# A change to a kernel

A Trainium2 kernel in Tile. Each change is traced through the code before it is run; then its result is given, and at the end why.

## The kernel

This version passes the check below. Parts that the changes do not touch are left out, as marked.

~~~python
from contextlib import ExitStack
from itertools import chain
# ... lines 3 to 9 stand in the diff
BF16 = mybir.dt.bfloat16
F8 = mybir.dt.float8e4
AF = mybir.ActivationFunctionType
OP = mybir.AluOpType
AX = mybir.AxisListType
PSUM = bass.MemoryType.PSUM
P = 128
D = 512
KD = D // P
EPS = 1e-5
ALPHA = 0.2
KEEP = 64.0
NO = -128.0
RANGE = 32.0
STEP = 2.0 ** 68
@with_exitstack
def kernel_body(
    ctx: ExitStack,
    tc: tile.TileContext,
    x, adj,
    l0_w_nb, l0_b_nb, l0_w_line, l0_b_line,
    l1_w_self, l1_b_self, l1_w_nb, l1_b_nb, l1_w_comb, l1_b_comb,
    l2_w, l2_a,
    l3_w1, l3_a1, l3_wo, l3_ao, l3_lin1_w, l3_lin1_b, l3_lin2_w, l3_lin2_b,
    out,
):
    nc = tc.nc
    N = x.shape[0]
    NT = -(-N // P)
    FULL = N // P
    H, HO = l2_w.shape[0], l2_w.shape[2]
    HC = HO + 1
    FF = l3_lin1_w.shape[1]
    KF = FF // P
    def rows(t):
        return min(P, N - t * P)
    def bcast(vec, n):
        return bass.AP(tensor=vec.tensor, offset=vec.offset, ap=[[0, P], [1, n]])
    const = ctx.enter_context(tc.tile_pool(name="const", bufs=1))
    big = ctx.enter_context(tc.tile_pool(name="big", bufs=1))
    dram = ctx.enter_context(tc.tile_pool(name="dram", bufs=1, space=bass.MemoryType.DRAM))
    ident = const.tile([P, P], F32, name="ident")
    make_identity(nc, ident)
    identb = const.tile([P, P], BF16, name="identb")
    nc.vector.tensor_copy(identb, ident)
    G = 8
    ones = const.tile([P, P], F32, name="ones")
    nc.vector.memset(ones, 1.0)
    half = const.tile([P, 1], F32, name="half")
    nc.vector.memset(half, -0.5)
    iso = const.tile([P, NT], F32, name="iso")
# ... lines 61 to 68 stand in the diff
    nc.gpsimd.memset(maskT[:, NT - 1, :], 0.0)
    nc.gpsimd.memset(maskT[:, :, N:], 0.0)
    r0_dram = dram.tile([N, D], F32, name="r0_dram")
    x1_dram = dram.tile([N, D], F32, name="x1_dram")
    z1_dram = dram.tile([N, D], F32, name="z1_dram")
    x2_dram = dram.tile([N, D], F32, name="x2_dram")
    x3_dram = dram.tile([N, D], F32, name="x3_dram")
    o_dram = [dram.tile([N, D], F32, name=f"o_dram{i}") for i in range(2)]
    behind = []
    def pe(ins):
        for i in ins.ins if isinstance(ins.ins, tuple) else (ins.ins,):
            if behind:
                tc.add_manual_dep(i, behind[0], mybir.DependencyInfo(
                    mybir.DependencyClass.NoSync, mybir.DependencyReason.DATA), reason="order")
            behind[:] = [i.name]
    def as_it_comes(ins):
        return ins
    def layer_norm(pool, y, n, dst):
        st = pool.tile([P, 6], F32, name="ln_st")
        nc.vector.bn_stats(st[:n], y)
        mv = pool.tile([P, 2], F32, name="ln_mv")
        nc.vector.bn_aggr(mv[:n], st[:n])
        rs = pool.tile([P, 1], F32, name="ln_rs")
        nc.vector.tensor_scalar(rs[:n], mv[:n, 1:2], EPS, None, op0=OP.add)
        nc.gpsimd.tensor_tensor(rs[:n], rs[:n], half[:n], OP.pow)
        nc.vector.tensor_scalar(dst, y, mv[:n, 0:1], rs[:n], op0=OP.subtract, op1=OP.mult)
    def transposed(pool, psum, src, n, name, order=as_it_comes):
        ps = psum.tile([P, KD, P], F32, name="ps_tr")
        for k in range(KD):
            order(nc.tensor.transpose(ps[:, k, :n], src[:, k * P:(k + 1) * P], ident[:n, :n]))
# ... lines 99 to 107 stand in the diff
                pe(nc.tensor.transpose(ps[:, ko, :], wr[:, ko * P:(ko + 1) * P], ident))
            nc.vector.tensor_copy(dst[:, :, ki * P:(ki + 1) * P], ps)
    fast = ctx.enter_context(ExitStack())
    ahead = fast.enter_context(tc.tile_pool(name="ahead", bufs=2))
    def weight_tile():
        return ahead.tile([P, KD, 2, D // 2 + H], F32, name="w", bufs=1)
    def weight():
        return weight_tile().rearrange("p k a c -> p (k a c)")[:, :KD * D].rearrange("p (k c) -> p k c", k=KD)
    def early(first, n, make):
        made = {}
        def get(i, **how):
            for j in range(len(made), min(i + first + 1, n)):
                made[j] = make(j, **how)
            return made[i]
        return get
    def load_weight(dst, src, queue):
        queue.dma_start(dst, src.rearrange("(k p) c -> p k c", p=P))
    def fetched(src, t, n, pool=ahead, name="rows", bufs=None):
        x_ = pool.tile([P, D], F32, name=name, bufs=bufs or (3 if pool is ahead else None))
        nc.sync.dma_start(x_[:n], src[t * P:t * P + n, :])
        return x_[:n]
    def head_weights(dst, src, k):
        return dst.rearrange("p (h o) -> p h o", h=H), src[:, k * P:(k + 1) * P, :].rearrange("h p o -> p h o")
    def one_weight(dst, src, k):
        return dst, src[k * P:(k + 1) * P, :]
    def head_vectors(a):
        return [bass.AP(tensor=a.tensor, offset=a.offset + i * HO, ap=[[0, P], [2 * HO, H], [1, HO]]) for i in range(2)]
    def one_vector(a):
        return [bass.AP(tensor=a.tensor, offset=a.offset + i * D, ap=[[0, P], [D, 1], [1, D]]) for i in range(2)]
    atts = ((l2_w, head_weights, head_vectors(l2_a), H), (l3_w1, head_weights, head_vectors(l3_a1), H),
# ... lines 138 to 150 stand in the diff
        nc.gpsimd.memset(yH[:, NT - 1, :].bitcast(F32), 0.0)
        nc.gpsimd.memset(yL[:, NT - 1, :].bitcast(F32), 0.0)
        ps_tr = phase.enter_context(tc.tile_pool(name="ps_tr", bufs=2, space=PSUM))
        ps_mm = phase.enter_context(tc.tile_pool(name="ps_mm", bufs=1, space=PSUM))
        ps_a = phase.enter_context(tc.tile_pool(name="ps_a", bufs=4, space=PSUM))
        sums = lambda dtype=F32, shape=(P, D): ps_a.tile(list(shape), dtype, name="acc", tag="acc")
        sm = phase.enter_context(tc.tile_pool(name="l01", bufs=2))
        def bias(src):
            b = sm.tile([P, D], F32, name="bias", bufs=1)
            nc.scalar.dma_start(b, src)
            return b
        def keep_y(t, n, pm):
            nc.scalar.copy(yH[:n, t, :], pm[:n])
            return nc.vector.tensor_sub(yL[:n, t, :], pm[:n], yH[:n, t, :].bitcast(F32))
        def product(xT, n, w, which, order=as_it_comes):
            pm = ps_mm.tile([P, D], F32, name=f"pm{which}")
# ... lines 167 to 216 stand in the diff
                if t > 1:
                    lows[t] = keep_y(t, n, product(xTs(t), n, wnT, 0, order))
# ... lines 219 to 254 stand in the diff
                    r0 = fetched(r0_dram, t, n)
# ... lines 256 to 261 stand in the diff
                    yield
            wnb, wself = [], weight2
            acc = sm.tile([P, D], F32, name="u")
            bias1 = sm.tile([P, D], F32, name="bias1", bufs=1)
            def weights1():
                spare = st.tile([P, KD, D], F32, name="spare", tag="spare")
                first = weight()
                nc.sync.dma_start(bias1, bcast(l1_b_comb, D))
                for i, (w_in, b_in, wc, dst) in enumerate(((l1_w_self, l1_b_self, first, wself),
                                                           (l1_w_nb, l1_b_nb, spare, None))):
                    bc = sm.tile([P, KD], F32, name="bc")
                    with nc.allow_non_contiguous_dma(reason="512 numbers, once"):
                        nc.sync.dma_start(bc, b_in.rearrange("(k p) -> p k", p=P))
                    load_weight(wc, l1_w_comb[i * D:(i + 1) * D, :], nc.sync)
                    if i == 0:
                        yield
                    if dst is None:
                        dst = weight()
                        wnb.append(dst)
                    for m in range(KD):
                        xT = transposed(ahead, ps_tr, fetched(w_in, m, P), P, "xT")
                        yield
                        nc.scalar.copy(dst[:, m, :], product(xT, P, wc, 1))
                        if i == 0 and m == 0:
                            nc.vector.tensor_scalar(acc, wc[:, 0, :], bc[:, 0:1], None, op0=OP.mult)
                        else:
                            nc.vector.scalar_tensor_tensor(acc, wc[:, m, :], bc[:, m:m + 1], acc,
                                                           op0=OP.mult, op1=OP.add)
                        yield
                pm = ps_mm.tile([P, D], F32, name="pm1")
                nc.tensor.matmul(pm, ones, acc, start=True, stop=True)
                nc.vector.tensor_add(bias1, pm, bias1)
                yield
            def vectors():
                spare = st.tile([P, KD, D], F32, name="spare", tag="spare")
                steps = [(layer, i, k) for layer in range(len(atts)) for i in range(2) for k in range(KD)]
                def load(s):
                    layer, i, k = steps[s]
                    w_src, w_view, a_srcs, heads = atts[layer]
                    ab, wr = spare[:, s // KD % 2, :], spare[:, 2 + s % 2, :]
                    if k == 0:
                        nc.sync.dma_start(ab.rearrange("p (h o) -> p h o", h=heads), a_srcs[i])
                    nc.sync.dma_start(*w_view(wr, w_src, k))
                    return ab, wr
                nxt = load(0)
                yield
                for s, (layer, i, k) in enumerate(steps):
                    (ab, wr), nxt = nxt, load(s + 1) if s + 1 < len(steps) else None
                    heads = atts[layer][3]
                    nc.vector.tensor_mul(wr, wr, ab)
# ... lines 312 to 345 stand in the diff
            for t in range(NT):
# ... lines 347 to 352 stand in the diff
                u = sm.tile([P, D], F32, name="u")
                nc.vector.tensor_add(u[:n], pm[:n], bias1[:n])
                nc.gpsimd.dma_start(z1_dram[t * P:t * P + n, :], u[:n])
                next(todo, None)
        with ExitStack() as ph:
            st = ph.enter_context(tc.tile_pool(name="l1b", bufs=2))
            for t in range(NT):
                n = rows(t)
                x1 = fetched(x1_dram, t, n, st, "x1")
                z1 = fetched(z1_dram, t, n, st, "z1")
                pa = sums()
                for g0 in range(0, NT, G):
                    g1 = min(g0 + G, NT)
                    mf = st.tile([P, G, P], F32R, name="mf")
                    nc.scalar.copy(mf[:, :g1 - g0, :], maskT[:, g0:g1, t * P:(t + 1) * P])
                    for j in range(g0, g1):
                        for y in (yH, yL):
                            nc.tensor.matmul(pa, mf[:, j - g0, :], y[:, j, :],
                                             start=(j == 0 and y is yH), stop=(j == NT - 1 and y is yL))
                u = sm.tile([P, D], F32, name="u")
                nc.vector.scalar_tensor_tensor(u[:n], pa[:n], rdeg[:n, t:t + 1], z1, op0=OP.mult, op1=OP.add)
                nc.vector.scalar_tensor_tensor(u[:n], u[:n], 0.0, x1, op0=OP.max, op1=OP.add)
                layer_norm(sm, u[:n], n, u[:n])
                nc.gpsimd.dma_start(x2_dram[t * P:t * P + n, :], u[:n])
    late = fast.enter_context(tc.tile_pool(name="late", bufs=1))
    R2 = late.tile([P, NT, D], F32, name="R2")
    nc.gpsimd.memset(R2[:, NT - 1, :], 0.0)
    vcol = late.tile([P, NT + 2, H], F32, name="vcol")
    bcol = late.tile([P, NT, H], F32, name="bcol")
# ... lines 382 to 388 left out
    for g in range(4):
        rows_m = ident[:, 32 * g:32 * g + 3 * H].rearrange("p (h i) -> p h i", i=3)
        rows_c = ident[:, 32 * g:32 * g + 12].rearrange("p (k q i) -> p k q i", k=2, q=2)
        nc.vector.tensor_reduce(pick_m[:, g], rows_m, AX.X, OP.add)
        nc.vector.tensor_reduce(pick_c[:, g], rows_c, AX.X, OP.add)
# ... lines 394 to 398 left out
    nc.vector.tensor_scalar(rdeg, iso, 0.0, None, op0=OP.is_equal, op1=OP.add, accum_out=okc[:, 3:4])
    expected = float(P * NT * (3 * H + 1))
    def split(pool, dst, src):
        rest = pool.tile([P, NT, H], F32, name="rest", bufs=1)[:, :src.shape[1], :src.shape[2]]
        nc.vector.tensor_copy(dst[:, :, :, 0], src)
        nc.vector.tensor_sub(rest, src, dst[:, :, :, 0])
        nc.vector.tensor_copy(dst[:, :, :, 1], rest)
        nc.vector.tensor_sub(rest, rest, dst[:, :, :, 1])
        nc.vector.tensor_copy(dst[:, :, :, 2], rest)
    def project(name, source, layer, v_dram, cuts):
        w_src, w_view, _, heads = atts[layer]
        w = weight_tile()
        hh = max(heads // 2, 1)
        for k in range(KD):
            for a in range(2):
                src = (w_src[4 * a:4 * a + 4, k * P:(k + 1) * P, :].rearrange("h p o -> p h o") if heads > 1 else
                       w_src[k * P:(k + 1) * P, a * D // 2:(a + 1) * D // 2].rearrange("p (h o) -> p h o", h=1))
                nc.scalar.dma_start(w[:, k, a, :D // 2].rearrange("p (h o) -> p h o", h=hh), src)
        nc.gpsimd.tensor_copy(w[:, :, :, D // 2:D // 2 + heads], wa[:, layer, :, :, :heads])
        with ExitStack() as ph:
            sm = ph.enter_context(tc.tile_pool(name=f"{name}_s", bufs=2))
            ps_tr = ph.enter_context(tc.tile_pool(name=f"{name}_ptr", bufs=2, space=PSUM))
            ps_mm = ph.enter_context(tc.tile_pool(name=f"{name}_pmm", bufs=2, space=PSUM))
            ps_v = ph.enter_context(tc.tile_pool(name=f"{name}_pv", bufs=2, space=PSUM))
            width = max(z - a for a, z in cuts) * P
            xs = early(1, NT, lambda t: source(sm, t, rows(t)))
            xTs = early(0, NT, lambda t: transposed(ahead, ps_tr, xs(t), rows(t), "xT"))
            for t in range(NT):
                n = rows(t)
                xT = xTs(t)
                pm = [ps_mm.tile([P, D // 2 + H], F32, name=f"pm{a}") for a in range(2)]
                for k in range(KD):
                    for a in range(2):
                        nc.tensor.matmul(pm[a][:n, :D // 2 + heads], xT[:, k, :n], w[:, k, a, :D // 2 + heads],
                                         start=(k == 0), stop=(k == KD - 1))
# ... lines 434 to 436 left out
                nc.vector.tensor_copy(d, pm[1][:n, D // 2:D // 2 + heads])
                b = sm.tile([P, H], F32, name="b")
                nc.vector.tensor_scalar(b[:n, :heads], pm[0][:n, D // 2:D // 2 + heads], -RANGE, RANGE,
                                        op0=OP.max, op1=OP.min)
                nc.scalar.activation(ecol[:n, t, :heads], d, AF.Exp, scale=ALPHA)
                nc.scalar.activation(ucol[:n, t, :heads], d, AF.Exp, scale=1.0 - ALPHA)
                for a in range(2):
                    to, src = R2[:n, t, a * D // 2:(a + 1) * D // 2], pm[a][:n, :D // 2]
                    if heads > 1:
                        nc.vector.tensor_mul(to.rearrange("p (h o) -> p h o", h=hh),
                                             src.rearrange("p (h o) -> p h o", h=hh),
                                             ecol[:n, t, a * hh:(a + 1) * hh, None].to_broadcast([n, hh, HO]))
                    else:
                        nc.scalar.activation(to, src, AF.Copy, scale=ecol[:n, t, 0:1])
                if heads > 1:
                    nc.scalar.activation(vcol[:n, t, :], b[:n, :], AF.Exp, scale=ALPHA - 1.0)
                    nc.gpsimd.tensor_scalar(bcol[:n, t, :], ucol[:n, t, :], -STEP * (1.0 + 2.0 ** -22), None,
                                            op0=OP.mult)
                a, z = next(c for c in cuts if c[0] <= t < c[1])
                if t == a:
                    vrow = sm.tile([heads, width], F32, name="vrow", bufs=1)
                ps = ps_v.tile([P, P], F32, name="ps_v")
                nc.tensor.transpose(ps[:heads, :n], b[:n, :heads], ident[:n, :n])
                nc.scalar.activation(vrow[:, (t - a) * P:(t - a) * P + n], ps[:heads, :n], AF.Exp, scale=ALPHA - 1.0)
                if t == z - 1:
                    cols = slice(a * P, a * P + (z - 1 - a) * P + n)
                    nc.sync.dma_start(v_dram[:, cols], vrow[:, :cols.stop - cols.start])
                    if heads > 1:
# ... lines 465 to 467 left out
                        for k in range(2):
                            nc.vector.tensor_scalar(pairs_c[:, a:z, :, k, 6 * k:6 * k + 3], parts_m[:, a:z, k::2, :],
                                                    -1.0, None, op0=OP.mult)
# ... lines 471 to 477 left out
            nc.vector.tensor_scalar(sq, sq, RANGE * RANGE, None, op0=OP.is_le, op1=OP.add,
                                    accum_out=okc[:, layer:layer + 1])
    class Weights:
        def __init__(self, stack, name, blocks, v_dram):
            self.blocks, self.v_dram = blocks, v_dram
            self.W = max(self.width(b) for b in range(len(blocks)))
            self.pool = stack.enter_context(tc.tile_pool(name=f"{name}_att", bufs=2))
        def width(self, b):
            return sum(rows(t) for t in range(*self.blocks[b]))
        def load(self, b, h):
            c0, w = self.blocks[b][0] * P, self.width(b)
            v = self.pool.tile([P, self.W], F32, name="v_bc", bufs=3 if self.W > 512 else 2)
            nc.sync.dma_start(v[:, :w], self.v_dram[h, c0:c0 + w].partition_broadcast(P))
            return v
        def weights(self, b, h, j, v):
            c0, w = self.blocks[b][0] * P, self.width(b)
            e = self.pool.tile([P, self.W], F32, name="e", bufs=4)
            nc.vector.scalar_tensor_tensor(e[:, :w], v[:, :w], ucol[:, j, h:h + 1], maskT[:, j, c0:c0 + w],
                                           op0=OP.max, op1=OP.mult)
            return e
        def above(self, b, h, j, e):
            w = self.width(b)
            c = self.pool.tile([P, self.W], F8, name="c", bufs=11)
            nc.scalar.activation(c[:, :w], e[:, :w], AF.Sigmoid, bias=bcol[:, j, h:h + 1], scale=STEP, saturate=False)
            return c
    nb = 2
    cuts = [-((-NT * i) // nb) for i in range(nb + 1)]
    blocks = list(zip(cuts[:-1], cuts[1:]))
    def heads_attention(name, att, dst):
        with ExitStack() as ph:
            ps_o = ph.enter_context(tc.tile_pool(name=f"{name}_po", bufs=4, space=PSUM))
            ps_d = ph.enter_context(tc.tile_pool(name=f"{name}_pd", bufs=1, space=PSUM))
            ps_t = ph.enter_context(tc.tile_pool(name=f"{name}_pt", bufs=2, space=PSUM))
            sm = ph.enter_context(tc.tile_pool(name=f"{name}_sm", bufs=2))
# ... lines 512 to 519 left out
            def copied(p):
                dT = sm.tile([P, Q], F32, name="dT")
                nc.scalar.copy(dT, p[:, :Q])
                return dT
            def folded(dT, pick):
                m = pick.shape[1]
                ps = ps_t.tile([P, 512], F32, name="ps_t")
                for t in range(3):
                    pe(nc.tensor.matmul(ps[:, m * t:m * t + m], dT[:, t * P:(t + 1) * P], pick, start=True, stop=True))
                return ps[:, :3 * m].rearrange("p (t g c) -> p t g c", t=3, g=4)
            def masks(b, p):
                c00 = att.blocks[b][0] * P
                for j in range(NT):
                    for g, c0, c1 in groups(b):
                        pe(nc.tensor.matmul(p[32 * g:32 * g + 3 * H, :c1 - c0], parts_m[:, j].rearrange("p h i -> p (h i)"),
                                            maskT[:, j, c00 + c0:c00 + c1], start=(j == 0), stop=(j == NT - 1)))
                    if j % 4 == 3:
                        yield
                dT = copied(p)
                yield
                ps = folded(dT, pick_m.rearrange("p g h -> p (g h)"))
                yield
                nc.vector.tensor_copy(sums_m[b].rearrange("p (g t) h -> p t g h", g=4), ps)
            def divisors(b, p, pair):
                for j, hs, cs in pair:
                    for h, c in zip(hs, cs):
                        for g, c0, c1 in groups(b):
                            pe(nc.tensor.matmul(p[32 * g:32 * g + 12, :c1 - c0], parts_c[:, j, h, :], c[:, c0:c1],
                                                start=(j == 0 and h == hs[0]), stop=(j == NT - 1 and h == hs[1])))
            def finish(b, h0, p, pair, oT):
# ... lines 550 to 553 left out
                yield
                yield
                sums = folded(dT, pick_c.rearrange("p g k q -> p (g k q)")).rearrange("p t g (k q) -> p t g k q", k=2)
                yield
                full = min(t1, FULL) - t0
                rc = sm.tile([P, 12, 2], F32, name="rc")
                by = lambda x_: x_.rearrange("p (g t) k -> p t g k", g=4)
                def turned(a0):
                    ps = ps_t.tile([P, 512], F32, name="ps_t").rearrange("p (t c) -> p t c", c=P)
                    for t in range(a0, min(a0 + 4, nt)):
                        n = rows(t0 + t)
                        pe(nc.tensor.transpose(ps[:n, t - a0, :], oT[:, a0 // 4, (t - a0) * P:(t - a0) * P + n], ident))
                    return ps
                def divided(a0, ps):
                    a1 = min(a0 + 4, nt)
                    o = sm.tile([P, 4, P], F32, name="o", bufs=3)
                    for n, a, z in [(P, a0, min(a1, full)), (rows(NT - 1), max(a0, full), a1)]:
# ... lines 571 to 573 left out
                        nc.vector.tensor_mul(o[:n, a - a0:z - a0].rearrange("p t (k c) -> p t k c", k=2),
                                             ps[:n, a - a0:z - a0].rearrange("p t (k c) -> p t k c", k=2),
                                             rc[:n, a:z, :, None].to_broadcast([n, m, 2, HO]))
                        r0 = (t0 + a) * P
                        rows_ = dst[r0:r0 + (m - 1) * P + n, h0 * HO:(h0 + 2) * HO]
# ... lines 579 to 582 left out
                for a0 in range(0, nt, 4):
                    ps = turned(a0)
                    yield
                    if a0 == 0:
                        nc.vector.tensor_mul(by(rc), sums[:, :, :, :, 1], by(vcol[:, t0:t0 + 12, h0:h0 + 2]))
                        nc.vector.tensor_add(by(rc), by(rc), sums[:, :, :, :, 0])
                        nc.vector.tensor_add(rc, rc, sums_m[b][:, :, h0:h0 + 2])
                        nc.vector.tensor_scalar(rc, rc, 1e-30, None, op0=OP.max)
                        nc.vector.reciprocal(rc, rc)
                    divided(a0, ps)
                    yield
            sums_m = [sm.tile([P, 12, H], F32, name="sums_m") for b in range(len(att.blocks))]
            for _ in masks(0, pd[1]):
                pass
            todo = iter(())
            for r, (b, h0) in enumerate(runs):
                w = att.width(b)
                parts = [(c, min(c + 4 * P, w)) for c in range(0, w, 4 * P)]
                hs = (h0, h0 + 1)
                vs = [att.load(b, h) for h in hs]
                po = [ps_o.tile([P, 512], F32, name="po", tag="po") for _ in parts]
                pair = []
                for j in range(NT):
                    es = [att.weights(b, h, j, v) for h, v in zip(hs, vs)]
                    cs = [att.above(b, h, j, e) for h, e in zip(hs, es)]
                    for i, (c0, c1) in enumerate(parts):
                        for k, (h, e) in enumerate(zip(hs, es)):
                            pe(nc.tensor.matmul(po[i][HO * k:HO * k + HO, :c1 - c0], R2[:, j, h * HO:(h + 1) * HO],
                                                e[:, c0:c1], start=(j == 0), stop=(j == NT - 1)))
# ... lines 612 to 615 left out
                    next(todo, None)
                oT = sm.tile([P, 3, 512], F32, name="oT", bufs=1)
                for i, (c0, c1) in enumerate(parts):
                    nc.scalar.copy(oT[:, i, :c1 - c0], po[i][:, :c1 - c0])
                todo = finish(b, h0, pd[r % 2], pair, oT)
                if h0 == H - 4 and b + 1 < len(att.blocks):
                    todo = chain(todo, masks(b + 1, pd[r % 2]))
            for _ in todo:
                pass
    def elu(pool, dst, src, n, w):
        e = pool.tile([P, D], F32, name="spare", bufs=2)
        nc.vector.tensor_scalar(e[:n, :w], src, 0.0, None, op0=OP.min)
        nc.scalar.activation(e[:n, :w], e[:n, :w], AF.Exp)
        nc.vector.tensor_scalar(dst, src, 0.0, None, op0=OP.max)
        nc.vector.scalar_tensor_tensor(dst, e[:n, :w], -1.0, dst, op0=OP.add, op1=OP.add)
    def plain(sm, t, n):
        return fetched(x2_dram, t, n)
    def summed(sm, t, n):
        o, x2 = fetched(o_dram[0], t, n), fetched(x2_dram, t, n, late, "spare", 2)
# ... lines 635 to 642 left out
    class Last:
        def __init__(self, ph, tag, flat, pool=None):
            self.ps_l = ph.enter_context(tc.tile_pool(name=f"{tag}ps_l4", bufs=3 if pool else 2, space=PSUM))
            self.sm = sm = ph.enter_context(tc.tile_pool(name=f"{tag}sm4", bufs=2))
            self.pool = pool
            ends = (0, KD * FF, KD * FF + KF * D, KD * FF + KF * D + KD * 512)
            self.lin1, self.lin2, self.hT = (flat[:, a:b].rearrange("p (k f) -> p k f", k=k)
                                             for a, b, k in zip(ends[:-1], ends[1:], (KD, KF, KD)))
# ... lines 651 to 658 left out
        def finish(self, sums, den, w, t0, t1):
            sm, hT = self.sm, self.hT
            rc = sm.tile([P, 512], F32, name="rc", bufs=1)
            nc.vector.reciprocal(rc[:, :w], den)
            for k in range(KD):
                nc.vector.tensor_mul(hT[:, k, :w], sums[k], rc[:, :w])
                elu(sm, hT[:, k, :w], hT[:, k, :w], P, w)
                if k % 2:
                    yield
            for c0 in range(t0, t1, 2):
                yield from self.mlp(c0, min(c0 + 2, t1), hT[:, :, (c0 - t0) * P:])
        def mlp(self, t0, t1, h):
            sm = self.sm
            w = sum(rows(t) for t in range(t0, t1))
# ... lines 673 to 677 left out
            for t in range(t0, t1):
                n = rows(t)
                x3s[t] = fetched(x3_dram, t, n, self.pool or sm)
                nc.gpsimd.tensor_add(x3s[t], x3s[t], self.b2[:n])
            for f in range(KF):
                pl = self.ps_l.tile([P, 512], F32, name="pl")
                for k in range(KD):
                    nc.tensor.matmul(pl[:, :w], self.lin1[:, k, f * P:(f + 1) * P], h[:, k, :w],
                                     start=(k == 0), stop=(k == KD - 1))
                nc.scalar.activation(gT[:, f, :w], pl[:, :w], AF.Relu, bias=self.b1[:, f:f + 1])
                if f % 2:
                    yield
            for t in range(t0, t1):
                n = rows(t)
                pl = self.ps_l.tile([P, 512], F32, name="pl")
                for f in range(KF):
                    nc.tensor.matmul(pl[:n], gT[:, f, (t - t0) * P:(t - t0) * P + n], self.lin2[:, f, :],
                                     start=(f == 0), stop=(f == KF - 1))
                    if f == KF // 2 - 1:
                        yield
# ... lines 698 to 701 left out
                yield
    quads = [(t, min(t + 4, NT)) for t in range(0, NT, 4)]
    def last_attention(ph, att, last):
        ps_n = ph.enter_context(tc.tile_pool(name="ps_n4", bufs=1, space=PSUM))
        ps_d = ph.enter_context(tc.tile_pool(name="ps_d4", bufs=1, space=PSUM))
        todo = iter(())
        for b, (t0, t1) in enumerate(quads):
            w = att.width(b)
            v = att.load(b, 0)
            pn = [ps_n.tile([P, 512], F32, name=f"pn{k}") for k in range(KD)]
# ... lines 712 to 727 left out
            sums = [last.hT[:, k, :w] for k in range(KD)]
# ... lines 729 to 735 left out
            left, todo = todo, last.finish(sums, den[:, :w], w, t0, t1)
# ... lines 737 to 741 left out
        for _ in todo:
            pass
    vd = [dram.tile([heads, N], F32, name=f"v_dram{i}") for i, heads in enumerate((H, H, 1))]
    for i, (source, dst) in enumerate(((plain, o_dram[0]), (summed, o_dram[1]))):
# ... lines 746 to 754 left out
    with tc.tile_pool(name="okp", bufs=1, space=PSUM) as pp, tc.tile_pool(name="oks", bufs=1) as sp:
# ... lines 756 to 764 left out
    def general(ctx):
# ... lines 766 to 778 left out
        with tc.tile_pool(name="gmask", bufs=2) as lp, tc.tile_pool(name="gps_tb", bufs=2, space=PSUM) as ps_tb:
            for t in range(NT):
# ... lines 781 to 786 left out
                for j in range(NT):
                    w = rows(j)
                    ps = ps_tb.tile([P, P], BF16, name="ps_tb")
# ... lines 790 to 796 left out
        def project(name, before, w_src, w_view, a_srcs, heads):
            o = D // heads
            with ExitStack() as ph:
                wp = ph.enter_context(tc.tile_pool(name=f"g{name}_w", bufs=1))
                sm = ph.enter_context(tc.tile_pool(name=f"g{name}_s", bufs=3))
                ps_tr = ph.enter_context(tc.tile_pool(name=f"g{name}_ptr", bufs=2, space=PSUM))
                ps_mm = ph.enter_context(tc.tile_pool(name=f"g{name}_pmm", bufs=2, space=PSUM))
                w = wp.tile([P, KD, D], F32, name="w")
                for k in range(KD):
                    dst, src = w_view(w[:, k, :], w_src, k)
# ... lines 807 to 812 left out
                for t in range(NT):
# ... lines 814 to 816 left out
                    pm = ps_mm.tile([P, D], F32, name="pm")
# ... lines 818 to 836 left out
        class Attention:
# ... lines 838 to 846 left out
            def row_max(self, b, h):
                t0, t1 = self.blocks[b]
                w = self.width(b)
                cols = slice(t0 * P, t0 * P + w)
# ... lines 851 to 857 left out
                for c0 in range(t0, t1, 4):
                    c1 = min(c0 + 4, t1)
                    ps = self.ps_t.tile([P, 4, P], F32, name="ps_t")
# ... lines 861 to 869 left out
            def ahead(self, b, h):
# ... lines 871 to 875 left out
            def shifts(self, b):
                t0, t1 = self.blocks[b]
                nt, hs = t1 - t0, self.heads
                ts_ = slice(t0, t1)
# ... lines 880 to 897 left out
                for c0 in range(0, nt, 4):
                    c1 = min(c0 + 4, nt)
                    ps = self.ps_t.tile([P, 4, P], F32, name="ps_t")
# ... lines 901 to 906 left out
            def load_shifts(self, b, h):
                t0, _ = self.blocks[b]
                w = self.width(b)
                bc = self.pool.tile([P, 2, self.W], F32, name="bc", bufs=1)
                src = self.ab_dram.rearrange("(a h) n -> a h n", h=self.heads)[:, h, t0 * P:t0 * P + w]
                nc.sync.dma_start(bc[:, :, :w], src.partition_broadcast(P))
                return bc
            def weights(self, b, h, j, bc):
                t0, _ = self.blocks[b]
# ... lines 916 to 924 left out
        def heads_attention(name, add):
            with ExitStack() as ph:
                ps_t = ph.enter_context(tc.tile_pool(name=f"g{name}_pt", bufs=2, space=PSUM))
# ... lines 928 to 930 left out
                cuts = [(NT * i) // nb for i in range(nb + 1)]
                att = Attention(ph, name, H, list(zip(cuts[:-1], cuts[1:])), ps_t)
                def main(b, h, bc, meanwhile):
# ... lines 934 to 949 left out
                    for c0 in range(t0, t1, 4):
                        c1 = min(c0 + 4, t1)
                        ps = ps_t.tile([P, 4, P], F32, name="ps_t")
# ... lines 953 to 956 left out
                        for n, a, e_ in ((P, c0, min(c1, FULL)), (rows(NT - 1), max(c0, FULL), c1)):
# ... lines 958 to 963 left out
                            dst = xa[:n, a:e_, h * HO:(h + 1) * HO]
# ... lines 965 to 974 left out
                for b in range(nb):
                    bc = att.load_shifts(b, 0)
                    for h in range(H):
                        nxt = att.load_shifts(b, h + 1) if h + 1 < H else None
# ... lines 979 to 985 left out
        with ExitStack() as ph:
            ps_t = ph.enter_context(tc.tile_pool(name="gps_t4", bufs=1, space=PSUM))
# ... lines 988 to 1040 left out
~~~

## The check

Each version is built for the chip and then run in the instruction-level simulator with its race detector on. The run must end, and the outputs must be finite and agree with the reference within bounds. A version can fail by a data race, a semaphore race, a deadlock, NaN or inf, wrong values, a read of memory that it has not written, or a refusal by the build. The simulator fills memory that was never written with NaN and refuses most reads of bytes that still belong to an earlier tile. Tile gives a tile its slot at its first write; tiles of one tag take their slots in the order in which the code first writes them, while other ready work may be reordered; a deadlock over slots is found when the kernel is built.

## Change 1, to the kernel above

~~~diff
--- before.py
+++ after.py
@@ -3,7 +3,7 @@
 import concourse.bass as bass
 import concourse.tile as tile
 from concourse import mybir, bass_isa
-from concourse.masks import make_identity, make_upper_triangular
+from concourse.masks import make_identity
 from concourse._compat import with_exitstack
 F32 = mybir.dt.float32
 F32R = mybir.dt.float32r
@@ -61,8 +61,6 @@
     has = const.tile([P, NT], F32, name="has")
     rdeg = const.tile([P, NT], F32, name="rdeg")
     rkeep = const.tile([P, NT], F32, name="rkeep")
-    for c, value in ((iso, 0.0), (has, 0.0), (rdeg, 1.0), (rkeep, 1.0)):
-        nc.vector.memset(c, value)
     dcol = const.tile([P, NT, H], F32, name="dcol")
     nc.vector.memset(dcol, 0.0)
     maskT = big.tile([P, NT, NT * P], F8, name="maskT")
@@ -99,9 +97,9 @@
         dst = pool.tile([P, KD, P], F32, name=name)
         nc.scalar.copy(dst[:, :, :n], ps[:, :, :n])
         return dst
-    def transpose_weight(pool, psum, dst, src):
+    def transpose_weight(room, psum, dst, src):
         for ki in range(KD):
-            wr = pool.tile([P, D], F32, name="wr", bufs=4)
+            wr = room[ki]
             nc.sync.dma_start(wr, src[ki * P:(ki + 1) * P, :])
             ps = psum.tile([P, KD, P], F32, name="ps_tr")
             for ko in range(KD):
@@ -138,13 +136,15 @@
             (l3_wo, one_weight, one_vector(l3_ao), 1))
     wa = const.tile([P, 3, KD, 2, H], F32, name="wa")
     def leaky(dst, u):
-        nc.vector.scalar_tensor_tensor(dst, u, 0.01, u, op0=OP.mult, op1=OP.max)
+        return nc.vector.scalar_tensor_tensor(dst, u, 0.01, u, op0=OP.mult, op1=OP.max)
     with ExitStack() as phase:
         yp = phase.enter_context(tc.tile_pool(name="y", bufs=1))
-        upper = yp.tile([P, P], BF16, name="upper")
-        make_upper_triangular(nc, upper)
-        below = yp.tile([P, P], BF16, name="below")
-        nc.vector.tensor_scalar(below, upper, -1.0, 1.0, op0=OP.mult, op1=OP.add)
+        cnts = yp.tile([P, NT], F32, name="cnts")
+        nc.vector.memset(cnts, 1.0)
+        over = yp.tile([P, 1], BF16, name="over")
+        nc.vector.memset(over, 0.5)
+        gate = yp.tile([P, 1], F32, name="gate")
+        nc.vector.memset(gate, -STEP / 2)
         weight2 = yp.tile([P, KD, D], F32, name="weight2")
         yH = yp.tile([P, NT, D], F32R, name="yH")
         yL = yp.tile([P, NT, D], F32R, name="yL")
@@ -167,50 +167,54 @@
             for k in range(KD):
                 order(nc.tensor.matmul(pm[:n], xT[:, k, :n], w[:, k, :], start=(k == 0), stop=(k == KD - 1)))
             return pm
+        HERE = NT - 4
+        cuts = [(b, min(b + 4, NT)) for b in range(0, NT, 4)]
+        cuts = cuts[-1:] + cuts[:-1]
+        turns = [t for b in cuts for t in range(*b)]
+        def load_mask(i, m):
+            n = rows(turns[i])
+            nc.gpsimd.dma_start(m[:n], adj[turns[i] * P:turns[i] * P + n, :], max_dma_last_dim=N * 2)
+            return m
+        def count(i, m):
+            t, n = turns[i], rows(turns[i])
+            nc.scalar.activation(m[:n], m[:n], AF.Sigmoid, bias=gate[:n], scale=STEP, accum_out=cnts[:n, t:t + 1])
+        def place(i, m, places, half_):
+            n = rows(turns[i])
+            c0, c1 = ((0, N // 2), (N // 2, N))[half_]
+            nc.vector.tensor_tensor_scan(places[:n, c0:c1], m[:n, c0:c1], over[:n].to_broadcast([n, c1 - c0]),
+                                         places[:n, c0 - 1:c0] if half_ else -KEEP - 0.5, OP.add, OP.min)
+            nc.vector.tensor_mul(m[:n, c0:c1], m[:n, c0:c1], places[:n, c0:c1])
+        def turn(i, m, psum, order=as_it_comes):
+            t, n = turns[i], rows(turns[i])
+            for g0 in range(0, NT, G):
+                g1 = min(g0 + G, NT)
+                ps = psum()
+                for j in range(g0, g1):
+                    w = rows(j)
+                    order(nc.tensor.transpose(ps[:w, j - g0, :n], m[:n, j * P:j * P + w], identb[:n, :n]))
+                parts = [(P, g0, min(g1, FULL))] + ([(rows(FULL), FULL, NT)] if g1 > FULL else [])
+                for w, a, b in parts:
+                    if a < b:
+                        nc.scalar.copy(maskT[:w, a:b, t * P:t * P + n], ps[:w, a - g0:b - g0, :n], saturate=False)
+                yield
         def rows_of(src):
             return early(2, NT, lambda t: fetched(src, t, rows(t)))
         with ExitStack() as ph:
-            st = ph.enter_context(tc.tile_pool(name="l0a", bufs=2))
+            st = ph.enter_context(tc.tile_pool(name="l0a", bufs=1))
             wnT, wlT = weight(), weight2
-            def load_mask(t):
-                n = rows(t)
-                m = st.tile([P, N], BF16, name="m")
-                nc.gpsimd.dma_start(m[:n], adj[t * P:t * P + n, :], max_dma_last_dim=N * 2)
-                return m
-            def count(t, m):
-                n = rows(t)
-                cnt = sm.tile([P, 1], F32, name="cnt")
-                nc.vector.tensor_scalar(m[:n], m[:n], 0.0, None, op0=OP.is_gt, op1=OP.add, accum_out=cnt[:n])
-                one = slice(t, t + 1)
-                nc.vector.tensor_scalar(iso[:n, one], cnt[:n], 0.0, None, op0=OP.is_equal)
-                nc.vector.tensor_scalar(has[:n, one], cnt[:n], 0.0, None, op0=OP.is_gt)
-                nc.vector.tensor_scalar(rkeep[:n, one], cnt[:n], KEEP, 1.0, op0=OP.min, op1=OP.max)
-                nc.vector.tensor_scalar(rdeg[:n, one], cnt[:n], 1.0, None, op0=OP.max)
-            def turn(t, m, order=as_it_comes):
-                n = rows(t)
-                for g0 in range(0, NT, G):
-                    g1 = min(g0 + G, NT)
-                    ps = sums(BF16, (P, G, P))
-                    for j in range(g0, g1):
-                        w = rows(j)
-                        order(nc.tensor.transpose(ps[:w, j - g0, :n], m[:n, j * P:j * P + w], identb[:n, :n]))
-                    parts = [(P, g0, min(g1, FULL))] + ([(rows(FULL), FULL, NT)] if g1 > FULL else [])
-                    for w, a, b in parts:
-                        if a < b:
-                            nc.scalar.copy(maskT[:w, a:b, t * P:t * P + n], ps[:w, a - g0:b - g0, :n],
-                                           saturate=False)
+            room = [maskT[:, G + k, :4 * D].bitcast(F32) for k in range(2 * KD)]
             xs = rows_of(x)
             xTs = early(0, NT, lambda t, order=as_it_comes: transposed(ahead, ps_tr, xs(t), rows(t), "xT", order))
-            ms = {}
-            transpose_weight(st, ps_tr, wnT, l0_w_nb)
+            transpose_weight(room[:KD], ps_tr, wnT, l0_w_nb)
             lows = {}
             for t in range(2):
                 xT = xTs(t, order=pe)
                 lows[t] = keep_y(t, P, product(xT, P, wnT, 0, pe))
-            transpose_weight(st, ps_tr, wlT, l0_w_line)
+            transpose_weight(room[KD:], ps_tr, wlT, l0_w_line)
             b_line = bias(bcast(l0_b_line, D))
-            for i in range(2):
-                ms[i] = load_mask(i)
+            masks = early(1, HERE, lambda i: load_mask(i, st.tile([P, N], BF16, name="m", bufs=3)))
+            masks(0)
+            counted = turned = 0
             for t in range(NT):
                 n = rows(t)
                 order = pe if t < 3 else as_it_comes
@@ -219,36 +223,57 @@
                 xT = xTs(t)
                 if t + 1 < NT:
                     xTs(t + 1)
-                for q in range(0 if t == 2 else t - 1, t) if t > 1 else ():
-                    turn(q, ms[q], order)
-                    if q + 2 < NT:
-                        ms[q + 2] = load_mask(q + 2)
+                while turned < counted:
+                    for _ in turn(turned, masks(turned), lambda: sums(BF16, (P, G, P)), order):
+                        pass
+                    turned += 1
+                now = counted < min(HERE, -(-(t + 1) * HERE // (NT - 2)))
+                if now:
+                    m, places = masks(counted), st.tile([P, N], BF16, name="places", bufs=1)
+                    count(counted, m)
+                    with tc.issue_after(lows[t].ins):
+                        place(counted, m, places, 0)
                 pm = product(xT, n, wlT, 1, order)
                 u = sm.tile([P, D], F32, name="u")
                 nc.vector.tensor_add(u[:n], pm[:n], b_line[:n])
-                leaky(u[:n], u[:n])
+                low = leaky(u[:n], u[:n])
                 nc.gpsimd.tensor_add(u[:n], u[:n], xs(t))
                 nc.gpsimd.dma_start(r0_dram[t * P:t * P + n, :], u[:n])
-                with tc.issue_after(lows[t].ins):
-                    count(t, ms[t])
-            turn(NT - 1, ms[NT - 1])
-            nc.vector.reciprocal(rkeep, rkeep)
-            nc.vector.reciprocal(rdeg, rdeg)
+                if now:
+                    with tc.issue_after(low.ins):
+                        place(counted, m, places, 1)
+                    counted += 1
         with ExitStack() as ph:
             st = ph.enter_context(tc.tile_pool(name="l0b", bufs=1))
             b_nb = bias(bcast(l0_b_nb, D))
-            cuts = [(b, min(b + 4, NT)) for b in range(0, NT, 4)]
-            cuts = cuts[-1:] + cuts[:-1]
-            def kept(cum, b, j):
+            def kept(b, j):
                 cols, w = slice(b[0] * P, b[1] * P), (b[1] - b[0]) * P
-                nc.tensor.matmul(cum[:, :w], upper, maskT[:, j, cols], start=(j == 0), stop=True, skip_group_check=True)
                 kT = st.tile([P, 512], F32R, name="kT", bufs=2)
-                nc.vector.scalar_tensor_tensor(kT[:, :w], cum[:, :w], KEEP, maskT[:, j, cols],
-                                               op0=OP.is_le, op1=OP.mult)
+                nc.vector.tensor_scalar(kT[:, :w], maskT[:, j, cols], 0.0, None, op0=OP.is_lt)
                 return kT
-            def begin(b):
-                cum = ps_mm.tile([P, D], F32, name="pm0")
-                return cum, kept(cum, b, 0)
+            def other_masks():
+                places = st.tile([P, KD * D * 2], BF16, name="spare", tag="spare")
+                for i in range(HERE, NT):
+                    m = load_mask(i, ahead.tile([P, 2 * KD * (D + 2 * H)], BF16, name="w", tag="w", bufs=1)[:, :N])
+                    for _ in range(5):
+                        yield
+                    count(i, m)
+                    yield
+                    yield
+                    for half_ in range(2):
+                        place(i, m, places, half_)
+                        yield
+                        yield
+                    psum = (ps_mm.tile([P, G, P], BF16, name=f"pm{k % 2}") for k in range(3))
+                    for _ in turn(i, m, lambda: next(psum)):
+                        yield
+                nc.vector.tensor_scalar(iso, cnts, 0.0, None, op0=OP.is_equal)
+                nc.vector.tensor_scalar(rdeg, cnts, 1.0, None, op0=OP.max)
+                nc.vector.reciprocal(rdeg, rdeg)
+            def reciprocals(ts_):
+                one = rkeep[:, ts_]
+                nc.vector.tensor_scalar(one, cnts[:, ts_], KEEP, 1.0, op0=OP.min, op1=OP.max)
+                nc.vector.reciprocal(one, one)
             def finish(ts_, us):
                 for t in ts_:
                     n, u = rows(t), us[t]
@@ -256,6 +281,7 @@
                     nc.vector.tensor_add(u[:n], u[:n], b_nb[:n])
                     leaky(u[:n], u[:n])
                     yield
+                    nc.vector.tensor_scalar(has[:n, t:t + 1], cnts[:n, t:t + 1], 0.0, None, op0=OP.is_gt)
                     nc.vector.scalar_tensor_tensor(u[:n], u[:n], has[:n, t:t + 1], r0, op0=OP.mult, op1=OP.add)
                     layer_norm(sm, u[:n], n, u[:n])
                     nc.gpsimd.dma_start(x1_dram[t * P:t * P + n, :], u[:n])
@@ -312,34 +338,31 @@
                     nc.vector.tensor_reduce(wa[:, layer, k, i, :heads],
                                             wr.rearrange("p (h o) -> p h o", h=heads), AX.X, OP.add)
                     yield
-            todo, later = iter(()), chain(weights1(), vectors())
-            cum, kT = begin(cuts[0])
+            todo, first, later = iter(()), other_masks(), chain(weights1(), vectors())
+            kT = kept(cuts[0], 0)
             for i, b in enumerate(cuts):
                 ts_ = range(*b)
-                cols, w = slice(b[0] * P, b[1] * P), (b[1] - b[0]) * P
                 pa = {t: sums() for t in ts_}
                 for j in range(NT):
                     if j + 1 < NT:
-                        nc.tensor.matmul(cum[:, :w], below, maskT[:, j, cols], start=False, stop=True,
-                                         skip_group_check=True)
-                        nxt = kept(cum, b, j + 1)
+                        nxt = kept(b, j + 1)
                     elif i + 1 < len(cuts):
-                        cum, nxt = begin(cuts[i + 1])
+                        nxt = kept(cuts[i + 1], 0)
                     for t in ts_:
                         for y in (yH, yL):
                             nc.tensor.matmul(pa[t], kT[:, (t - b[0]) * P:(t - b[0] + 1) * P], y[:, j, :],
                                              start=(j == 0 and y is yH), stop=(j == NT - 1 and y is yL))
                     kT = nxt
                     next(todo, None)
-                    if i == 1 and j > 1 or i > 1 and j % 2 or i == 0 and j == 2:
-                        next(later, None)
+                    next(chain(first, later) if i else first, None)
+                reciprocals(slice(*b))
                 us = {}
                 for t in ts_:
                     n = rows(t)
                     us[t] = st.tile([P, D], F32, name=f"u{t - b[0]}")
                     nc.scalar.activation(us[t][:n], pa[t][:n], AF.Copy, scale=rkeep[:n, t:t + 1])
                 todo = finish(ts_, us)
-            for _ in later:
+            for _ in chain(first, later):
                 pass
             xs = rows_of(x1_dram)
             xTs = early(0, NT, lambda t: transposed(ahead, ps_tr, xs(t), rows(t), "xT"))
@@ -347,6 +370,7 @@
                 n = rows(t)
                 xT = xTs(t)
                 keep_y(t, n, product(xT, n, wnb[0], 0))
+                nc.vector.tensor_scalar(maskT[:, t, :], maskT[:, t, :], 0.0, None, op0=OP.not_equal, saturate=False)
                 if t + 1 < NT:
                     xTs(t + 1)
                 pm = product(xT, n, wself, 1)
~~~

### Trace

1. The diff in order.
 - The upper-triangular import goes.
 - The memsets of `iso`, `has`, `rdeg`, `rkeep` go.
 - `transpose_weight` stages in slices of `maskT` (`room`) instead of tag `wr`.
 - `leaky` returns its instruction.
 - `upper`/`below` give way to `cnts`, `over`, `gate` in pool `y`.
 - `load_mask`, `count`, `place`, `turn` are new or rewritten; `cuts`, `turns`, `HERE` are set.
 - `l0a` holds `m` (bufs 3) and `places` (bufs 1), and `turn` is paced by `turned`/`counted`.
 - `l0b`: `kept` loses its matmul. `other_masks` uses tags `spare`, `w`, `pm0`, `pm1`. `reciprocals` is new.
 - The last mask rewrite to 0/1 sits in the layer 1 loop.

2. Sizes. N is not printed. Twelve tiles per block and two blocks give NT ≤ 24. `room` needs index G+7 = 15, so NT ≥ 16. NT = 22 with N = 2708 serves as the worked case: FULL = 21, the last tile has 20 rows, HERE = 18.

3. Order of turns. `cuts` is (20,22), (0,4), ..., (16,20), so `turns` is 20, 21, 0..19. Indices 0..17 are tiles 20, 21, 0..15, handled in `l0a`. Indices 18..21 are tiles 16..19, exactly the last block.

4. Pacing in `l0a`. The bound is ceil((t+1)*18/20): 1 at t=0, 2 at t=1, 9 at t=8, 9 at t=9 (no count), 18 at t=18. Each trip counts at most one. `turned` catches up a trip later, so all 18 are turned by t=19, before the loop ends.

5. Do three `m` slots deadlock? On a trip with `counted`=c, mask c-1 is turned first, then `masks(c)` makes c+1. Its slot last held mask c-2, whose turn was traced earlier. No wait points forward.

6. `issue_after` edges. Half 0 goes behind `lows[t]`, traced before it in every trip (t=0,1 before the loop). Half 1 goes behind `low`. Both name earlier Vector instructions, and the next trip's turn is traced later still. With `order=pe` at t=1, the transposes chain behind the t=0 products, which need none of them. No cycle.

7. Staging in `maskT`. `maskT[:, G + k, :4 * D].bitcast(F32)` is 2048 fp8 bytes, or 512 F32, in rows 8..15. The row pitch of 2816 is a multiple of four. The DMA writes all 512 before the transposes read. Turns of tiles 20 and 21 write columns from 2560; tile 0 writes column 0 of rows 8..15 after the weight transposes in code order, over tracked bytes. Every byte is later replaced: rows 8..15 have w=128, columns 0..N come from turns, and the tail columns are memset beyond 2048. No staging bytes survive.

8. Values. Sigmoid of STEP*m - STEP/2 gives 0 or 1 for a 0/1 adjacency. The scan starts at -64.5, adds m and takes min with 0.5. After the first neighbour it is -63.5, after the 64th -0.5, after the 65th 0.5. -64.5 is 129/2, eight significand bits, exact in bf16, so the carry `places[:n, c0 - 1:c0]` into half 1 is exact. The product is negative for kept edges and 0.5 for surplus ones. Fp8 rounding of 63.5 keeps the sign, and -0.0 is not below 0. `is_lt` yields the old `cum <= KEEP` mask.

9. Operands. Partitions start at 0 for both scan inputs. Is a bf16 initial legal? The Trainium skill, in its page on DVE scalar operands, allows a pointer scalar at its own dtype. The builder's own check on scan output in bf16 is not visible; no sum is rounded here.

10. Counts. `cnts` starts at 1.0, so unused rows give iso 0, rdeg 1, rkeep 1, as the removed memsets did. `accum_out` writes `cnts[:n, t]` in fp32. `has[:n]` is written just before its read in `finish`. `iso` and `rdeg` are written in full by `other_masks`, `rkeep` by block. Nothing printed reads `has` elsewhere.

11. `other_masks` timing. One mask takes 5+2+4+3 = 14 yields, four take 56. The steps are 22 per block, so it ends in block i=2. Block (16,20) is i=5, and its first `kept` is traced at the end of i=4. Block 0 reads only tiles 20 and 21, ready already. A fresh `chain` per step resumes the same generators.

12. Slots there. `places` is 4096 bf16 = 8192 B, equal to `spare`. The `w` tile is 2*4*528 bf16 = 8448 B, equal to the weight tile for H=8. Mask 18 waits for `wnT`, whose reads precede it; `weight()` in `weights1` comes after mask 21. `psum` yields three tiles for ceil(22/8) = 3 groups, each 2048 B, one bank. `cum` no longer holds `pm0`.

13. Space in `l0a`, rounding tiles to 32 B. const: 512+256+512+32+4*96+704+768+32+32 = 3232. maskT 61952. y: 96+32+32+8192+90112 = 98464. ahead: 8448+6144+4096 = 18688. l01: 2048+4096+2048+256 = 8448. l0a: 4*5440 = 21760. The sum is 212544 against about 208 KiB, which the Trainium skill's SBUF page gives as usable. It fits by a few hundred bytes, for this N. `l0b` needs 4096+8192+8192 = 20480, less.

14. Restoring 0/1. `not_equal` rewrites `maskT[:, t, :]` for every t in the layer 1 loop, after all `kept` reads and before the `l1b` and attention reads. The `saturate` argument on this Vector call has no printed precedent on that instruction.

15. Forecast. No ordering, value or coverage fault was found. The riskiest new access is the staging of weights in `maskT`, closed by the full overwrite in `turn` and the later program order. What remains is the margin of a few hundred bytes and builder checks on the scan and on `saturate`, so a pass is expected.

Verdict before the run: it passes the check (chance of passing: 77 in 100).

### Result

The version passed the check. It also gave the right result on a Trainium2 chip.

## Why change 1 passed

A near version produced NaN or inf:

~~~text
NonfiniteError: maskT_80 has 501 nan elements, 1.5289306640625%
~~~

From that version to this one:

~~~diff
--- before.py
+++ after.py
@@ -100,5 +100,5 @@
     def transpose_weight(room, psum, dst, src):
         for ki in range(KD):
-            wr = room[:, ki, :]
+            wr = room[ki]
             nc.sync.dma_start(wr, src[ki * P:(ki + 1) * P, :])
             ps = psum.tile([P, KD, P], F32, name="ps_tr")
@@ -203,14 +203,13 @@
             st = ph.enter_context(tc.tile_pool(name="l0a", bufs=1))
             wnT, wlT = weight(), weight2
-            room = maskT[:, NT - 14:NT - 8, :].rearrange("p t c -> p (t c)").bitcast(F32)
-            room = room[:, :2 * KD * D].rearrange("p (k c) -> p k c", c=D)
+            room = [maskT[:, G + k, :4 * D].bitcast(F32) for k in range(2 * KD)]
             xs = rows_of(x)
             xTs = early(0, NT, lambda t, order=as_it_comes: transposed(ahead, ps_tr, xs(t), rows(t), "xT", order))
-            transpose_weight(room[:, :KD], ps_tr, wnT, l0_w_nb)
+            transpose_weight(room[:KD], ps_tr, wnT, l0_w_nb)
             lows = {}
             for t in range(2):
                 xT = xTs(t, order=pe)
                 lows[t] = keep_y(t, P, product(xT, P, wnT, 0, pe))
-            transpose_weight(room[:, KD:], ps_tr, wlT, l0_w_line)
+            transpose_weight(room[KD:], ps_tr, wlT, l0_w_line)
             b_line = bias(bcast(l0_b_line, D))
             masks = early(1, HERE, lambda i: load_mask(i, st.tile([P, N], BF16, name="m", bufs=3)))
~~~

The rule is in the code: a byte lent from `maskT` must be rewritten before it is read as a mask. `maskT[:, :, N:]` is zeroed early, and `turn` never writes it, because its last tile covers only `n` columns.

The near version's `room` flattened whole rows `NT - 14` to `NT - 9`, so weight bytes replaced the pad zeros of all but the last of them. `kept` reads whole tiles, pads included. Some weight bytes read as fp8 are NaN.

The message fits. 501 / 0.015289306640625 = 32768 = 128 × 256, the two-tile block `cuts[0]`. A last block of two tiles and NT between 16 and 24 leave 18 or 22. Six rows of an 18-tile mask hold 13824 bytes, short of the 16384 needed, so NT is 22. The message names no reading instruction; `kept(cuts[0], j)` is likely.

The passing version lends `maskT[:, G + k, :4 * D]`: rows 8 to 15, columns 0 to 2047. The turns of tiles 0 to 15 rewrite exactly those columns at full height, and the pad starts beyond column 2688. The turns are written after the weight transposes that read `wr`, and Tile tracks those accesses.

The trace in hindsight. Step 7 decided it: staging lies inside bytes that `turn` rewrites, and the pad is outside. It also holds a wrong statement, "tile 0 writes column 0": that turn writes columns 0 to 127 of every row. The conclusion stands.

Recounted and right: the pacing bounds, 14 yields per mask and 56 in all, and the 8448-byte tile.

Step 2 took N = 2708 as a guess; the near message supports 22 tiles but not N, so step 13's margin of a few hundred bytes rests on it. The pass settles the builder doubts of steps 9 and 14, the bf16 scan and `saturate=False` on `not_equal`, and that the space suffices.

To carry over. When a change borrows part of a live buffer as scratch, compare the borrowed bytes with those that later writes replace, padding that only an early memset filled included.
